# A change to a kernel

A Trainium2 kernel in Tile. Each change is traced through the code before it is run; then its result is given, and at the end why.

## The inputs

The reference program's inputs, by name, type and shape:

~~~text
L0_attn_x: float32 [4, 512, 128]
L0_attn_W_dq: float32 [64, 128]
L0_attn_W_uq: float32 [128, 64]
L0_attn_W_dkv: float32 [64, 128]
L0_attn_W_uk: float32 [128, 64]
L0_attn_W_uv: float32 [128, 64]
L0_attn_W_o: float32 [128, 128]
L0_ffn_router_w: float32 [128, 8]
L0_ffn_w0_kernel: float32 [8, 128, 688]
L0_ffn_w1_kernel: float32 [8, 128, 688]
L0_ffn_wo_kernel: float32 [8, 688, 128]
L1_attn_Wq: float32 [128, 128]
L1_attn_Wk: float32 [128, 128]
L1_attn_Wv: float32 [128, 128]
L1_attn_Wo: float32 [128, 128]
L1_attn_bo: float32 [128]
L1_ffn_Wr1: float32 [128, 32]
L1_ffn_br1: float32 [32]
L1_ffn_Wr2: float32 [32, 8]
L1_ffn_br2: float32 [8]
L1_ffn_Ws1: float32 [128, 512]
L1_ffn_bs1: float32 [512]
L1_ffn_Ws2: float32 [512, 128]
L1_ffn_bs2: float32 [128]
L1_ffn_We1: float32 [8, 128, 512]
L1_ffn_be1: float32 [8, 512]
L1_ffn_We2: float32 [8, 512, 128]
L1_ffn_be2: float32 [8, 128]
~~~

## The kernel

This version passes the check below. Parts that the changes do not touch are left out, as marked.

~~~python
import math
from contextlib import ExitStack
import concourse.bass as bass
import concourse.tile as tile
from concourse import mybir
from concourse.masks import make_identity
from concourse._compat import with_exitstack
F32 = mybir.dt.float32
F32R = mybir.dt.float32r
BF16 = mybir.dt.bfloat16
U32 = mybir.dt.uint32
AF = mybir.ActivationFunctionType
ALU = mybir.AluOpType
AX = mybir.AxisListType
P = 128
B, T, C = 4, 512, 128
NQ = T // P
NH, HD = 16, 8
NBLK = 4
SCALE = 1.0 / math.sqrt(HD)
EPS = 1e-5
NE = 8
BIG = 1e30
MASKED = -(2.0**100)
NG = 4
CAP = 64
SLOTS = NG * CAP
H = 688
NHC = 6
TAIL = H - 5 * P
I = 512
NIC = I // P
LOW = C // 4
def bc(ap, axis, shape):
    return ap.unsqueeze(axis).to_broadcast(shape)
def merge(*streams):
    live = []
    for n, (gen, marks) in enumerate(streams):
        live.append([marks[0][0], n, 0, gen, marks])
    while live:
        it = min(live, key=lambda x: x[:2])
        _, n, k, gen, marks = it
        try:
            next(gen)
        except StopIteration:
            live.remove(it)
            continue
        k += 1
        for (t0, k0), (t1, k1) in zip(marks, marks[1:]):
            if k <= k1 or (t1, k1) == marks[-1]:
                it[0] = t0 + (t1 - t0) * (k - k0) / (k1 - k0)
                break
        it[2] = k
@with_exitstack
def macaron_kernel(
    ctx: ExitStack,
    tc: tile.TileContext,
    x_in,
    W_dq,
    W_uq,
    W_dkv,
    W_uk,
    W_uv,
    W_o,
# ... lines 65 to 86 left out
):
    nc = tc.nc
    const = ctx.enter_context(tc.tile_pool(name="const", bufs=1))
    wpool = ctx.enter_context(tc.tile_pool(name="wpool", bufs=1))
    ln = ctx.enter_context(tc.tile_pool(name="ln", bufs=2))
    dram = ctx.enter_context(tc.tile_pool(name="dram", bufs=1, space=bass.MemoryType.DRAM))
    big = ctx.enter_context(tc.tile_pool(name="big", bufs=3, space=bass.MemoryType.PSUM))
    acc = ctx.enter_context(tc.tile_pool(name="acc", bufs=2, space=bass.MemoryType.PSUM))
    def big_tile(name):
        return big.tile([P, 2, 512], F32, tag="big", name=name)
    def acc_tile(name):
        return acc.tile([P, 512], F32, tag="acc", name=name)
    def raw(ap):
        return ap.bitcast(F32)
# ... lines 101 to 103 left out
    for b in range(B):
        xb = const.tile([P, NQ, C], F32, tag=f"x{b}", name=f"x{b}")
        nc.sync.dma_start(out=xb, in_=x_v[b])
        xs.append(xb)
    rw = const.tile([P, NE], F32, tag="rw", name="rw")
    nc.scalar.dma_start(out=rw, in_=router_w)
    ident = const.tile([P, P], F32, tag="ident", name="ident")
    make_identity(nc, ident)
    ident_h = const.tile([P, P], BF16, tag="ident_h", name="ident_h")
    nc.vector.tensor_copy(ident_h, ident)
    ones_h = const.tile([P, P], BF16, tag="ones_h", name="ones_h")
    nc.vector.memset(ones_h, 1.0)
    upper_h = const.tile([P, P], BF16, tag="upper_h", name="upper_h")
    neg_h = const.tile([P, P], BF16, tag="neg_h", name="neg_h")
    with tc.tile_pool(name="masks", bufs=1) as mp:
        m = mp.tile([P, P], F32, tag="m", name="m_upper")
        nc.gpsimd.memset(m, 1.0)
        nc.gpsimd.affine_select(
            out=m, in_=m, pattern=[[1, P]], compare_op=ALU.is_gt, fill=0.0, base=0, channel_multiplier=-1
        )
        nc.vector.tensor_copy(upper_h, m)
        m = mp.tile([P, P], F32, tag="m2", name="m_neg")
        nc.gpsimd.memset(m, 0.0)
        nc.gpsimd.affine_select(
            out=m, in_=m, pattern=[[-1, P]], compare_op=ALU.is_ge, fill=MASKED, base=0, channel_multiplier=1
        )
        nc.vector.tensor_copy(neg_h, m)
    iota_c = const.tile([P, CAP], F32, tag="iota_c", name="iota_c")
# ... lines 132 to 134 left out
    iota_m = const.tile([P, NE], F32, tag="iota_m", name="iota_m")
# ... lines 136 to 138 left out
    base_r = const.tile([P, 2 * NG, NE], F32, tag="base_r", name="base_r")
    nc.gpsimd.iota(
        base_r.rearrange("p (j g) e -> p j g e", j=2),
        pattern=[[0, 2], [CAP, NG], [SLOTS, NE]],
        base=0,
        channel_multiplier=0,
        allow_small_or_imprecise_dtypes=True,
    )
    mhalf = const.tile([P, NQ], F32, tag="mhalf", name="mhalf")
    nc.gpsimd.memset(mhalf, -0.5)
    def load(ap, rows, cols, name):
        t = const.tile([rows, cols], F32, tag=name, name=name)
        nc.scalar.dma_start(out=t, in_=ap)
        return t
    wr1 = load(Wr1, C, LOW, "wr1")
    br1_t = load(br1.rearrange("(p o) -> p o", o=1), LOW, 1, "br1")
    wr2 = const.tile([LOW + 1, NE], F32, tag="wr2", name="wr2")
    nc.scalar.dma_start(out=wr2[0:LOW, :], in_=Wr2)
    nc.scalar.dma_start(out=wr2[LOW : LOW + 1, :], in_=br2.rearrange("(o e) -> o e", o=1))
    b2 = const.tile([NE + 1, C], F32, tag="b2", name="b2")
    nc.scalar.dma_start(out=b2[0:NE, :], in_=be2)
    nc.scalar.dma_start(out=b2[NE : NE + 1, :], in_=bs2.rearrange("(o c) -> o c", o=1))
    bo_b = const.tile([P, C], F32, tag="bo", name="bo")
    nc.scalar.dma_start(out=bo_b, in_=bo.partition_broadcast(P))
    b1 = const.tile([P, NE + 1, NIC], F32, tag="b1", name="b1")
    wqk0 = [const.tile([P, 2, C], F32R, tag=f"wqk0_{k}", name=f"wqk0_{k}") for k in range(2)]
    wv0 = const.tile([P, C], F32, tag="wv0", name="wv0")
    wqkv1 = const.tile([P, 3, C], F32, tag="wqkv1", name="wqkv1")
    wo1 = const.tile([P, 4, C], F32, tag="wo1", name="wo1")
    def layernorm(b, name):
        st = ln.tile([P, NQ, 6], F32, tag="st", name=f"st_{name}")
        mv = ln.tile([P, NQ, 2], F32, tag="mv", name=f"mv_{name}")
# ... lines 171 to 173 left out
        var = ln.tile([P, NQ], F32, tag="var", name=f"var_{name}")
        nc.vector.tensor_scalar(var, mv[:, :, 1], EPS, None, ALU.add)
        rstd = ln.tile([P, NQ], F32, tag="rstd", name=f"rstd_{name}")
        nc.gpsimd.tensor_tensor(rstd, var, mhalf, ALU.pow)
        xn = ln.tile([P, NQ, C], F32, tag="xn", name=f"xn_{name}")
# ... lines 179 to 183 left out
    def transpose_batch(src, name):
        ps = acc_tile(f"pst_{name}")
        for t in range(NQ):
            nc.tensor.transpose(ps[:, t * P : (t + 1) * P], src[:, t, :], ident)
        return ps
    def split(dst_hi, dst_lo, src, hi_engine="act", lo_engine="dve"):
        if hi_engine == "act":
            nc.scalar.copy(dst_hi, src)
        else:
            nc.vector.tensor_copy(dst_hi, src)
        eng = nc.vector if lo_engine == "dve" else nc.gpsimd
        eng.tensor_tensor(dst_lo, src, raw(dst_hi), ALU.subtract)
    def product3(ps, w_hi, w_lo, x_hi, x_lo, start=True, stop=True):
        nc.tensor.matmul(ps, lhsT=w_hi, rhs=x_hi, start=start, stop=False)
        nc.tensor.matmul(ps, lhsT=w_hi, rhs=x_lo, start=False, stop=False)
        nc.tensor.matmul(ps, lhsT=w_lo, rhs=x_hi, start=False, stop=stop)
    def first_of(dst, val, best, n, pool, name):
        shape = [P, n, NE]
        t = pool.tile(shape, F32, tag="r_eq", name=f"eq_{name}")
        nc.vector.tensor_tensor(t, val, best.to_broadcast(shape), ALU.is_equal)
        nc.vector.tensor_tensor(t, t, bc(iota_m, 1, shape), ALU.mult)
        low = pool.tile([P, n, 1], F32, tag="r_low", name=f"low_{name}")
        nc.vector.tensor_reduce(low, t, AX.X, ALU.min)
        nc.vector.tensor_tensor(dst, bc(iota_m, 1, shape), low.to_broadcast(shape), ALU.is_equal)
    def top2(lg, n, m1, m2, pool, name, again):
        shape = [P, n, NE]
        def tmp(tag, last=NE):
            return pool.tile([P, n, last], F32, tag=tag, name=f"{tag}_{name}")
# ... lines 212 to 228 left out
        nc.vector.tensor_tensor(sel, sel, avail, ALU.add)
        if not again:
            nc.vector.scalar_tensor_tensor(sel, m1, -BIG, sel, ALU.mult, ALU.add)
        mx2 = tmp("r_mx2", 1)
# ... lines 233 to 235 left out
    def halves(h):
        return (2 * h, 2 * h + 1)
    def layer0(l0):
        u8 = l0.enter_context(tc.tile_pool(name="u8", bufs=4))
        u2 = l0.enter_context(tc.tile_pool(name="u2", bufs=20))
        ws = l0.enter_context(tc.tile_pool(name="ws", bufs=1))
        fw = l0.enter_context(tc.tile_pool(name="fw", bufs=2))
        rt = l0.enter_context(tc.tile_pool(name="rt", bufs=1))
        att = l0.enter_context(tc.tile_pool(name="att", bufs=2))
        attc = l0.enter_context(tc.tile_pool(name="attc", bufs=1))
        def wide(name, dt=F32R):
            return u8.tile([P, 4 * T], dt, tag="u8", name=name)
        def row(name, dt=F32):
            return u2.tile([P, T], dt, tag="u2", name=name)
        wh0 = wpool.tile([P, 4, 2, 11, P], F32R, tag="w", name="wh0")
        wd0 = [dram.tile([P, 2 * 11 * P], F32, tag=f"wd{e}", name=f"wd{e}") for e in range(1, NE, 2)]
        def load_w(e):
            r = wide(f"w0raw_{e}", F32)[:, 0 : 11 * P]
            tail = r[:, 10 * P : 11 * P].rearrange("p (u c) -> p u c", u=2)
            nc.gpsimd.memset(tail[:, :, TAIL:64], 0.0)
            for u, w in enumerate((w0_kernel, w1_kernel)):
                nc.sync.dma_start(out=r[:, 5 * u * P : 5 * (u + 1) * P], in_=w[e][:, 0 : 5 * P])
                nc.sync.dma_start(out=tail[:, u, 0:TAIL], in_=w[e][:, 5 * P : H])
            if e % 2:
                w = ws.tile([P, 2, 11, P], F32R, tag="ws", name=f"ws_{e}")
            else:
                w = wh0[:, e // 2]
            dst = w.rearrange("p s k c -> p s (k c)")
            split(dst[:, 0, :], dst[:, 1, :], r)
            if e % 2:
                nc.sync.dma_start(out=wd0[e // 2], in_=raw(dst).rearrange("p s c -> p (s c)"))
            return w
        def reload_w(e, name):
            if e % 2 == 0:
                return wh0[:, e // 2]
            w = ws.tile([P, 2, 11, P], F32R, tag="ws", name=f"ws_{name}_{e}")
            nc.gpsimd.dma_start(out=w.rearrange("p s k c -> p (s k c)"), in_=wd0[e // 2])
            return w
        zero = const.tile([P, NH], F32, tag="zero", name="zero")
        nc.vector.memset(zero, 0.0)
        def small_weights():
            def loaded(ap, rows, cols, name):
                t = row(name)[0:rows, 0:cols]
                nc.scalar.dma_start(out=t, in_=ap)
                return t
            def transposed(t, rows, cols, name):
                ps = acc_tile(f"ps_{name}")
                nc.tensor.transpose(ps[0:cols, 0:rows], t, ident[0:rows, 0:rows])
                return ps[0:cols, 0:rows]
            def product(lhsT, rhs, m, n, name, keep=True):
                ps = acc_tile(f"ps_{name}")
                nc.tensor.matmul(ps[0:m, 0:n], lhsT=lhsT, rhs=rhs, start=True, stop=True)
                return kept(ps[0:m, 0:n], m, n, name) if keep else ps[0:m, 0:n]
            def kept(ps, m, n, name):
                t = row(name)[0:m, 0:n]
                nc.vector.tensor_copy(t, ps)
                return t
            R = 64
            dq = loaded(W_dq, R, C, "dq")
            uq = loaded(W_uq, C, R, "uq")
            uqT = kept(transposed(uq, C, R, "uqT"), R, C, "uqT")
            yield
            split(wqk0[0][:, 0, :], wqk0[0][:, 1, :], product(dq, uqT, C, C, "a", keep=False))
            yield
            aT = product(uqT, dq, C, C, "aT")
            uk = loaded(W_uk, C, R, "uk")
            dkv = loaded(W_dkv, R, C, "dkv")
            keffT = product(uk, aT, R, C, "keffT")
            split(wqk0[1][:, 0, :], wqk0[1][:, 1, :], product(dkv, keffT, C, C, "wk0", keep=False))
            yield
            uv = loaded(W_uv, C, R, "uv")
            wo_l = loaded(W_o, C, C, "wo_l")
            oT = kept(transposed(wo_l, C, C, "oT"), C, C, "oT")
            vf = product(uv, oT, R, C, "vf")
            nc.vector.tensor_copy(wv0, product(dkv, vf, C, C, "wv0p", keep=False))
            yield
            for k, ap in enumerate((Wq, Wk, Wv)):
                nc.vector.tensor_copy(wqkv1[:, k, :], transposed(loaded(ap, C, C, f"l1_{k}"), C, C, f"l1T_{k}"))
            yield
            wo_n = loaded(Wo, C, C, "l1_o")
            for k in range(4):
                four = row(f"four{k}")[:, 0:P]
                nc.vector.tensor_copy(
                    four.rearrange("p (i j) -> p i j", i=4), bc(wo_n[:, 32 * k : 32 * k + 32], 1, [P, 4, 32])
                )
                nc.vector.tensor_copy(wo1[:, k, :], transposed(four, C, C, f"l1T_o{k}"))
            yield
            nb = (NE + 1) * NIC
            b1r = row("b1r")[0:nb, 0:P]
            nc.scalar.dma_start(out=b1r[0 : NE * NIC, :], in_=be1.rearrange("e (k p) -> (e k) p", p=P))
            nc.scalar.dma_start(out=b1r[NE * NIC : nb, :], in_=bs1.rearrange("(k p) -> k p", p=P))
            nc.vector.tensor_copy(b1.rearrange("p e k -> p (e k)"), transposed(b1r, nb, P, "b1T"))
            yield
        def f0_prep(r, h, st):
            name = f"f0_{r}{h}"
            n = 2 * NG
            lg = rt.tile([P, 2, NG, NE], F32, tag="lg", name=f"lg_{name}")
            xns = []
            for i, b in enumerate(halves(h)):
# ... lines 335 to 337 left out
                xnT = row(f"xnT_{name}_{i}")
                nc.scalar.copy(xnT, ps)
                xns.append(xn)
                ps = acc_tile(f"ps_lg_{name}_{i}")
# ... lines 342 to 354 left out
            m12 = rt.tile([P, 2, NG, 2, NE], F32, tag="m12", name=f"m12_{name}")
# ... lines 356 to 359 left out
            W = NG * 2 * NE
            mh = rt.tile([P, 2, W], BF16, tag="mh", name=f"mh_{name}")
# ... lines 362 to 370 left out
            def tmp(tag):
                return rt.tile([P, n, NE], F32, tag=tag, name=f"{tag}_{name}")
# ... lines 373 to 375 left out
            first_n = rt.tile([P, NG, NE], F32, tag="first_n", name=f"first_n_{name}")
            nc.vector.tensor_scalar(first_n, cnt[:, :, 0, :], float(CAP), None, ALU.min)
            nc.vector.tensor_tensor(
                p2.rearrange("p (j g) e -> p j g e", j=2),
# ... lines 380 to 392 left out
            for g in range(NG):
                x2 = row(f"x2_{name}_{g}", F32R).rearrange("p (s t c) -> p s t c", s=2, t=2)
                split(x2[:, 0], x2[:, 1], xns[g // 2][:, 2 * (g % 2) : 2 * (g % 2) + 2, :])
                ds = []
                for j in range(2):
# ... lines 398 to 406 left out
                for s in range(2):
# ... lines 408 to 410 left out
                    for q in range(2):
                        nc.scalar.copy(
                            xe[q][:, s, :, g * CAP : (g + 1) * CAP],
                            ps[:, q * 256 : (q + 1) * 256].rearrange("p (e c) -> p e c", e=4),
# ... lines 415 to 417 left out
            idx = rt.tile([P, n, 2], U32, tag="idx", bufs=2, name=f"idx_{name}")
            gate = rt.tile([P, n, 2], F32, tag="gate", bufs=2, name=f"gate_{name}")
            rowf = rt.tile([P, n, 2], F32, tag="rowf", name=f"rowf_{name}")
# ... lines 421 to 423 left out
                nc.vector.tensor_reduce(rowf[:, :, s : s + 1], p, AX.X, ALU.add)
                nc.vector.scalar_tensor_tensor(kp, kp, 0.5, prob, ALU.mult, ALU.mult)
                nc.vector.tensor_reduce(gate[:, :, s : s + 1], kp, AX.X, ALU.add)
            nc.vector.tensor_copy(idx, rowf)
            st["idx"], st["gate"] = idx, gate
            yield
        def f0_start(r, h, st, first=None):
            name = f"f0_{r}{h}"
            eo_d = dram.tile([NE * SLOTS, C], F32, tag=f"eo{r}{h}", name=f"eo_{name}")
            st["eo"] = eo_d
            def hidden(e, m, w):
                x_hi, x_lo = (st["xe"][e // 4][:, s, e % 4, :] for s in range(2))
                hT = row(f"hT_{name}_{e}_{m}").rearrange("p (k c) -> p k c", k=2)
                ps = big_tile(f"ps_h_{name}_{e}_{m}").rearrange("p u (k c) -> p u k c", k=2)
                parts = [(u, k, 5 * u + 2 * m + k) for u in range(2) for k in range(2) if 2 * m + k < 5]
                if m == 2:
                    parts.append((0, 1, 10))
                for u, k, at in parts:
                    product3(ps[:, u, k, :], w[:, 0, at, :], w[:, 1, at, :], x_hi, x_lo)
                gl = row(f"gl_{name}_{e}_{m}").rearrange("p (k c) -> p k c", k=2)
                nc.scalar.activation(gl, ps[:, 0], AF.Gelu_apprx_tanh)
                if m < 2:
                    nc.vector.tensor_tensor(hT, gl, ps[:, 1], ALU.mult)
                else:
                    nc.vector.tensor_tensor(hT[:, 0, :], gl[:, 0, :], ps[:, 1, 0, :], ALU.mult)
                    nc.vector.tensor_tensor(
                        hT[0:TAIL, 1, :], gl[0:TAIL, 1, :], ps[64 : 64 + TAIL, 0, 1, :], ALU.mult
                    )
                return hT
            def outputs(e, hT):
                wo = fw.tile([P, NHC, C], F32, tag="wo", name=f"wo_{name}_{e}")
                full = (NHC - 1) * P
                nc.sync.dma_start(
                    out=wo[:, 0 : NHC - 1, :], in_=wo_kernel[e, 0:full, :].rearrange("(k p) c -> p k c", p=P)
                )
                nc.sync.dma_start(out=wo[0:TAIL, NHC - 1, :], in_=wo_kernel[e, full:H, :])
                ps = acc_tile(f"ps_o_{name}_{e}")
                for s in range(2):
                    for k in range(NHC):
                        K = P if k < NHC - 1 else TAIL
                        nc.tensor.matmul(
                            ps[:, s * C : (s + 1) * C],
                            lhsT=hT[k // 2][0:K, k % 2, s * P : (s + 1) * P],
                            rhs=wo[0:K, k, :],
                            start=(k == 0),
                            stop=(k == NHC - 1),
                        )
                eo = fw.tile([P, 2, C], F32, tag="eo", name=f"eo_{name}_{e}")
                nc.scalar.copy(eo.rearrange("p s c -> p (s c)"), ps[:, 0 : 2 * C])
                nc.sync.dma_start(
                    out=eo_d[e * SLOTS : (e + 1) * SLOTS, :].rearrange("(s p) c -> p s c", p=P), in_=eo
                )
            todo = [(e, m) for e in range(NE) for m in range(3)]
            hidden_of, ws_of = {}, {}
            pending = []
            def step():
                e, m = todo.pop(0)
                if e not in ws_of:
                    ws_of[e] = first(e) if first else reload_w(e, name)
                hidden_of.setdefault(e, []).append(hidden(e, m, ws_of[e]))
                if m == 2:
                    del ws_of[e]
                    if e + 1 < NE:
                        ws_of[e + 1] = first(e + 1) if first else reload_w(e + 1, name)
                    pending.append(e)
            def flush():
                outputs(pending[0], hidden_of.pop(pending[0]))
                pending.pop(0)
            st["todo"], st["pending"], st["step"], st["flush"] = todo, pending, step, flush
        def f0_steps(st, n):
            for _ in range(n):
                st["step"]()
                if st["pending"] and (len(st["todo"]) % 3 != 0 or not st["todo"]):
                    yield
                    st["flush"]()
                yield
            if not st["todo"]:
                while st["pending"]:
                    st["flush"]()
                    yield
        def f0_tail(r, h, st):
            name = f"f0_{r}{h}"
            for t in range(2 * NQ):
                i = (t % 2) * NG + t // 2
                y = fw.tile([P, 2, C], F32, tag="y2", bufs=2, name=f"y2_{name}_{t}")
                for s in range(2):
                    nc.gpsimd.indirect_dma_start(
                        out=y[:, s, :],
                        out_offset=None,
                        in_=st["eo"],
                        in_offset=bass.IndirectOffsetOnAxis(ap=st["idx"][:, i, s : s + 1], axis=0),
                    )
                xt = xs[2 * h + t // NQ][:, t % NQ, :]
                for s in range(2):
                    nc.vector.scalar_tensor_tensor(
                        xt, y[:, s, :], st["gate"][:, i, s : s + 1], xt, ALU.mult, ALU.add
                    )
                if t % 2:
                    yield
        stacks = [
            [dram.tile([NH * 32, T], F32, tag=f"stack{k}{u}", name=f"stack{k}{u}") for u in range(2)]
            for k in range(2)
        ]
        for k in range(2):
            last = row(f"last{k}")
            if k == 0:
                nc.vector.memset(last, 0.0)
            else:
                one = const.tile([P, 1], F32, tag="row1", name="row1")
                nc.vector.tensor_reduce(
                    one, ident.rearrange("p (h r) -> p h r", r=8)[:, :, 0:2], AX.XY, ALU.add
                )
                nc.vector.tensor_copy(last, one.to_broadcast([P, T]))
            for u in range(2):
                nc.sync.dma_start(
                    out=stacks[k][u].rearrange("(h r) t -> h r t", r=32)[:, 24:32, :], in_=last
                )
        vas = []
        for k in range(2):
            va = attc.tile([P, NQ, NH * 9 + 24], F32, tag=f"va{k}", name=f"va{k}")
# ... lines 544 to 546 left out
        mpad = attc.tile([P, NQ, 4, 32], F32R, tag="mpad", name="mpad")
        nc.vector.tensor_copy(mpad.rearrange("p t i d -> p (t i) d"), bc(zero, 2, [P, NQ * 4, 32]))
        def att_prep(b, st):
            name = f"a0_{b}"
            xn = layernorm(b, name)
            yield
            ps = transpose_batch(xn, name)
            xnT = row(f"xnT_{name}")
            nc.scalar.copy(xnT, ps)
            x2 = [row(f"xT{s}_{name}", F32R) for s in range(2)]
            split(*x2, xnT)
            yield
            for k in range(2):
                ps = acc_tile(f"ps_qk{k}_{name}")
                product3(ps, wqk0[k][:, 0, :], wqk0[k][:, 1, :], *x2)
                parts = [row(f"qk{k}{s}_{name}", F32R) for s in range(2)]
                split(*parts, ps)
                for c, s in enumerate(((0, 1, 0), (0, 0, 1))[k]):
                    nc.sync.dma_start(
                        out=stacks[k][b % 2].rearrange("(h r) t -> h r t", r=32)[:, HD * c : HD * (c + 1), :],
                        in_=raw(parts[s]),
                    )
                yield
            ps = acc_tile(f"ps_v_{name}")
            for t in range(NQ):
                nc.tensor.matmul(
                    ps[:, t * C : (t + 1) * C], lhsT=xnT[:, t * P : (t + 1) * P], rhs=wv0, start=True, stop=True
                )
            nc.vector.tensor_copy(
                vas[b % 2][:, :, 0 : NH * 9].rearrange("p t (h d) -> p t h d", d=9)[:, :, :, 1:9],
                ps.rearrange("p (t h d) -> p t h d", t=NQ, d=HD),
            )
            yield
        def att_load(b, blk, st):
            both = []
            for k in range(2):
                t = row(f"s{k}_{b}_{blk}", F32R)
                nc.gpsimd.dma_start(out=t, in_=stacks[k][b % 2][blk * P : (blk + 1) * P, :])
                both.append(t)
            st[blk] = both
        def quadrant(i):
            return slice(32 * i, 32 * i + 32)
        def maxima(b, blk, st):
            q, k = st[blk]
            name = f"m_{b}_{blk}"
            mneg = att.tile([P, NQ, 4], F32, tag="mneg", name=f"mneg_{name}")
            def part(pair, ts):
                ps = big_tile(f"ps_{name}_{pair}_{ts[0]}")
                at = 0
                for t in ts:
                    nk = (t + 1) * P
                    for u in range(2):
                        rows = quadrant(2 * pair + u)
                        nc.tensor.matmul(
                            ps[:, u, at : at + nk],
                            lhsT=q[rows, t * P : (t + 1) * P],
                            rhs=k[rows, 0:nk],
                            start=True,
                            stop=False,
                        )
                    for u in range(2):
                        nc.tensor.matmul(
                            ps[:, u, at + nk - P : at + nk], lhsT=ident_h, rhs=neg_h, start=False, stop=True
                        )
                    nc.vector.tensor_reduce(
                        mneg[:, t, 2 * pair : 2 * pair + 2], ps[:, :, at : at + nk], AX.X, ALU.max, negate=True
                    )
                    at += nk
            def end():
                split(mpad[:, :, :, 24], mpad[:, :, :, 25], mneg, hi_engine="dve")
                pt = acc_tile(f"pt_{name}")
                for t in range(NQ):
                    nc.tensor.transpose(
                        pt[:, t * P : (t + 1) * P], raw(mpad[:, t, :, :].rearrange("p i d -> p (i d)")), ident
                    )
                nc.vector.tensor_tensor(q, raw(q), pt, ALU.add)
            return [lambda p=p, ts=ts: part(p, ts) for p in range(2) for ts in ((0, 1), (2,), (3,))], end
        AT = {0: 0, 1: 0, 2: P, 3: 0}
        def attend(b, blk, st):
            q, k = st.pop(blk)
            name = f"s_{b}_{blk}"
            va = vas[b % 2]
            po = []
            es_of = {}
            def scores(kcs, pair):
                ps = big_tile(f"ps_{name}_{kcs[0]}_{pair}")
                width = 0
                for kc in kcs:
                    q0 = kc * P
                    for u in range(2):
                        rows = quadrant(2 * pair + u)
                        nc.tensor.matmul(
                            ps[:, u, AT[kc] : AT[kc] + T - q0],
                            lhsT=k[rows, kc * P : (kc + 1) * P],
                            rhs=q[rows, q0:T],
                            start=True,
                            stop=True,
                        )
                    width += T - q0
                es = att.tile([P, 2, T], F32, tag="es", bufs=4, name=f"es_{name}_{kcs[0]}_{pair}")
                nc.scalar.activation(es[:, :, 0:width], ps[:, :, 0:width], AF.Exp, scale=SCALE)
                for kc in kcs:
                    d = es[:, :, AT[kc] : AT[kc] + P]
                    nc.gpsimd.affine_select(
                        out=d,
                        in_=d,
                        pattern=[[0, 2], [1, P]],
                        compare_op=ALU.is_ge,
                        fill=0.0,
                        base=0,
                        channel_multiplier=-1,
                    )
                    es_of[kc, pair] = es
            def values(kc):
                if not po:
                    po.append(acc_tile(f"po_{name}"))
                q0 = kc * P
                for i in range(4):
                    at = 9 * (4 * blk + i)
                    nc.tensor.matmul(
                        po[0][quadrant(i), q0:T],
                        lhsT=va[:, kc, at : at + 32],
                        rhs=es_of[kc, i // 2][:, i % 2, AT[kc] : AT[kc] + T - q0],
                        start=(kc == 0),
                        stop=(kc == NQ - 1),
                    )
            oT = row(f"oT_{name}")
            def end():
                pt = acc_tile(f"pn_{name}")
                for t in range(NQ):
                    nc.tensor.transpose(pt[:, t * P : (t + 1) * P], oT[:, t * P : (t + 1) * P], ident)
                pv = pt.rearrange("p (t i d) -> p t i d", t=NQ, i=4)
                rec = att.tile([P, NQ, 4, 1], F32, tag="rec", name=f"rec_{name}")
                nc.vector.reciprocal(rec, pv[:, :, :, 0:1])
                y = att.tile([P, NQ, 32], F32, tag="y", name=f"y_{name}")
                nc.vector.tensor_tensor(
                    y.rearrange("p t (i d) -> p t i d", d=HD),
                    pv[:, :, :, 1 : 1 + HD],
                    rec.to_broadcast([P, NQ, 4, HD]),
                    ALU.mult,
                )
                to = xs[b][:, :, blk * 32 : (blk + 1) * 32]
                nc.gpsimd.tensor_tensor(to, to, y, ALU.add)
            return scores, values, lambda: nc.scalar.copy(oT, po[0]), end
        ast = [{} for _ in range(B)]
        def att_main(h, fst, steps):
            units = [(b, blk) for b in halves(h) for blk in range(NBLK)]
            def fill(n):
                for _ in range(n):
                    if fst["todo"]:
                        fst["step"]()
            def flush():
                if fst["pending"] and len(fst["todo"]) % 3 != 0:
                    fst["flush"]()
            for b, blk in units[0:2]:
                att_load(b, blk, ast[b])
            parts, end = maxima(*units[0], ast[units[0][0]])
            for part in parts:
                part()
                yield
            end()
            for n, (b, blk) in enumerate(units):
                if n + 2 < len(units):
                    att_load(*units[n + 2], ast[units[n + 2][0]])
                scores, values, copy, last = attend(b, blk, ast[b])
                more = n + 1 < len(units)
                parts, end = maxima(*units[n + 1], ast[units[n + 1][0]]) if more else ([lambda: None] * 6, None)
                for pair in range(2):
                    scores((0,), pair)
                yield
                flush()
                yield
                for pair in range(2):
                    scores((1,), pair)
                yield
                values(0)
                yield
                for pair in range(2):
                    scores((2, 3), pair)
                yield
                parts[0]()
                values(1)
                yield
                parts[1]()
                yield
                parts[2]()
                yield
                values(2)
                values(3)
                copy()
                yield
                for part in parts[3:6]:
                    part()
                    yield
                fill(steps[n] - steps[n] // 2)
                yield
                last()
                if more:
                    end()
                yield
                fill(steps[n] // 2)
                yield
        fst = {(r, h): {} for r in range(2) for h in range(2)}
        def prep(r, h):
            return f0_prep(r, h, fst[r, h])
        def tail(r, h):
            return f0_tail(r, h, fst[r, h])
        def span(gen, *marks):
            return gen, marks
        loaded_w = [load_w(0)]
        def first(e):
            if e + 1 < NE:
                loaded_w.append(load_w(e + 1))
            return loaded_w[e]
        for _ in prep(0, 0):
            pass
        f0_start(0, 0, fst[0, 0], first)
        f0_start(0, 1, fst[0, 1])
        f0_start(1, 0, fst[1, 0])
        f0_start(1, 1, fst[1, 1])
        def steps(r, h, n):
            return f0_steps(fst[r, h], n)
        merge(
            span(steps(0, 0, 24), (0, 0), (50, 32)),
            span(prep(0, 1), (4, 0), (40, 12)),
            span(small_weights(), (6, 0), (30, 8)),
            span(steps(0, 1, 8), (56, 0), (78, 11)),
            span(tail(0, 0), (56.5, 0), (64, 4)),
            span(att_prep(0, ast[0]), (65, 0), (76, 5)),
            span(att_prep(1, ast[1]), (80, 0), (100, 5)),
            span(att_main(0, fst[0, 1], [1] * 8), (78, 0), (170, 126)),
            span(prep(1, 0), (172, 0), (187, 12)),
            span(steps(0, 1, 8), (171, 0), (188, 11)),
            span(tail(0, 1), (190, 0), (195, 4)),
            span(att_prep(2, ast[2]), (195, 0), (206, 5)),
            span(att_prep(3, ast[3]), (210, 0), (230, 5)),
            span(steps(1, 0, 8), (188, 0), (210, 11)),
            span(att_main(1, fst[1, 0], [1] * 8), (210, 0), (302, 126)),
            span(prep(1, 1), (304, 0), (320, 12)),
            span(steps(1, 0, 8), (303, 0), (322, 11)),
            span(tail(1, 0), (325, 0), (340, 4)),
            span(steps(1, 1, 24), (324, 0), (376, 32)),
            span(tail(1, 1), (377, 0), (385, 4)),
        )
    def layer1(l1):
        fp = l1.enter_context(tc.tile_pool(name="f1", bufs=2))
        ap = l1.enter_context(tc.tile_pool(name="at1", bufs=1))
        apc = l1.enter_context(tc.tile_pool(name="at1c", bufs=1))
        w1f = wpool.tile([P, 4 * 2 * 11 * P], F32R, tag="w", name="w1")
        w1 = w1f[:, 0 : (NE + 1) * 2 * I].rearrange("p (e s c) -> p e s c", s=2, c=I)
        w2 = apc.tile([P, NE + 1, NIC, C], F32, tag="w2", name="w2")
        for e in (NE, *range(NE)):
            r = fp.tile([P, I], F32, tag="w1raw", name=f"w1raw_{e}")
            nc.sync.dma_start(out=r, in_=Ws1 if e == NE else We1[e])
            split(w1[:, e, 0, :], w1[:, e, 1, :], r)
            nc.sync.dma_start(
                out=w2[:, e], in_=(Ws2 if e == NE else We2[e]).rearrange("(k p) c -> p k c", p=P)
            )
        state = {}
        def prepare(n):
            b = n % B
            name = f"f1_{n}"
            xn = layernorm(b, name)
            ps = transpose_batch(xn, name)
            xnT = fp.tile([P, T], F32, tag="xnT", name=f"xnT_{name}")
            nc.scalar.copy(xnT, ps)
            x2 = [fp.tile([P, T], F32R, tag=f"xT{s}", name=f"xT{s}_{name}") for s in range(2)]
            split(*x2, xnT)
            ps = acc_tile(f"ps_r1_{name}")
            nc.tensor.matmul(ps[0:LOW, :], lhsT=wr1, rhs=xnT, start=True, stop=True)
            rT = fp.tile([LOW + 1, T], F32, tag="rT", name=f"rT_{name}")
            nc.gpsimd.memset(rT[LOW : LOW + 1, :], 1.0)
            nc.scalar.activation(rT[0:LOW, :], ps[0:LOW, :], AF.Relu, bias=br1_t)
            ps = acc_tile(f"ps_r2_{name}")
            for t in range(NQ):
                nc.tensor.matmul(
                    ps[:, t * NE : (t + 1) * NE],
                    lhsT=rT[:, t * P : (t + 1) * P],
                    rhs=wr2,
                    start=True,
                    stop=True,
                )
            lg = fp.tile([P, NQ, NE], F32, tag="lg", name=f"lg_{name}")
            nc.vector.tensor_copy(lg, ps[:, 0 : NQ * NE].rearrange("p (t e) -> p t e", e=NE))
            m1 = fp.tile([P, NQ, NE], F32, tag="m1", name=f"m1_{name}")
            m2 = fp.tile([P, NQ, NE], F32, tag="m2", name=f"m2_{name}")
            prob = top2(lg, NQ, m1, m2, fp, name, again=False)
            d = fp.tile([P, NQ, NE], F32, tag="d", name=f"d_{name}")
            nc.vector.tensor_tensor(d, m2, m1, ALU.subtract)
            nc.vector.tensor_tensor(d, d, prob, ALU.mult)
            g2 = fp.tile([P, NQ, 1], F32, tag="g2", name=f"g2_{name}")
            nc.vector.tensor_reduce(g2, d, AX.X, ALU.add)
            nc.scalar.activation(g2, g2, AF.Exp, scale=0.5)
            g1 = fp.tile([P, NQ, 1], F32, tag="g1", name=f"g1_{name}")
            nc.vector.tensor_scalar(g1, g2, 1.0, None, ALU.add)
            nc.vector.reciprocal(g1, g1)
            nc.vector.tensor_tensor(g2, g2, g1, ALU.mult)
# ... lines 844 to 846 left out
            w9 = fp.tile([P, NQ, NE + 1], F32, tag="w9", name=f"w9_{name}")
            nc.gpsimd.memset(w9, 1.0)
            nc.vector.tensor_tensor(w9[:, :, 0:NE], m1, m2, ALU.add)
            wh = fp.tile([P, NQ, NE + 1], F32, tag="wh", name=f"wh_{name}")
            nc.vector.tensor_scalar(wh, w9, 0.5, None, ALU.mult)
            ps = acc_tile(f"ps_w_{name}")
            for t in range(NQ):
                nc.tensor.transpose(ps[0 : NE + 1, t * P : (t + 1) * P], wh[:, t, :], ident)
            wT = fp.tile([NE + 1, T], F32, tag="wT", name=f"wT_{name}")
            nc.scalar.copy(wT, ps[0 : NE + 1, :])
            state[n] = x2, wh, wT
        def biases(n):
            b, wT = n % B, state[n][2]
            ps = acc_tile(f"ps_b_{n}")
            for t in range(NQ):
                nc.tensor.matmul(
                    ps[:, t * C : (t + 1) * C], lhsT=wT[:, t * P : (t + 1) * P], rhs=b2, start=True, stop=True
                )
            nc.vector.tensor_tensor(xs[b], xs[b], ps.rearrange("p (t c) -> p t c", c=C), ALU.add)
        def hidden(n, e):
            x2 = state[n][0]
            hT = fp.tile([P, NIC, T], F32, tag="hT", name=f"hT1_{n}_{e}")
            for half in range(NIC // 2):
                ps = big_tile(f"ps_h1_{n}_{e}_{half}")
                for u in range(2):
                    k = 2 * half + u
                    cols = slice(k * P, (k + 1) * P)
                    product3(ps[:, u, :], w1[:, e, 0, cols], w1[:, e, 1, cols], *x2)
                for u in range(2):
                    k = 2 * half + u
                    nc.scalar.activation(hT[:, k, :], ps[:, u, :], AF.Silu, bias=b1[:, e, k : k + 1])
            return hT
        def outputs(n, e, hT):
            b, wh = n % B, state[n][1]
            ps = acc_tile(f"ps_o1_{n}_{e}")
            for t in range(NQ):
                for k in range(NIC):
                    nc.tensor.matmul(
                        ps[:, t * C : (t + 1) * C],
                        lhsT=hT[:, k, t * P : (t + 1) * P],
                        rhs=w2[:, e, k, :],
                        start=(k == 0),
                        stop=(k == NIC - 1),
                    )
            for t in range(NQ):
                nc.vector.scalar_tensor_tensor(
                    xs[b][:, t, :],
                    ps[:, t * C : (t + 1) * C],
                    wh[:, t, e : e + 1],
                    xs[b][:, t, :],
                    ALU.mult,
                    ALU.add,
                )
        diags = []
        for k in range(2):
            dg = apc.tile([P, NBLK, 4, 4, 32], F32, tag=f"diag{k}", name=f"diag{k}")
            nc.gpsimd.memset(dg, 0.0)
            diags.append(dg)
        def attention(b):
# ... lines 906 to 909 left out
            xnT = ap.tile([P, 4, P], F32, tag="xnTa", name=f"xnT_a1_{b}")
            nc.scalar.copy(
                xnT.rearrange("c l (q p) -> c l q p", p=32), ps.rearrange("c (p q l) -> c l q p", q=4, l=4)
            )
            yield
            q = ap.tile([P, 4, C], F32, tag="q", name=f"q_{b}")
            k = ap.tile([P, 4, C], F32, tag="k", name=f"k_{b}")
            v = ap.tile([P, 4, HD, NH], F32, tag="v", name=f"v_{b}")
            for l in range(4):
# ... lines 919 to 925 left out
                )
                nc.scalar.copy(q[:, l, :], ps[:, 0:C])
                nc.scalar.copy(k[:, l, :], ps[:, C : 2 * C])
                nc.scalar.copy(v[:, l, :, :], ps[:, 2 * C : 3 * C].rearrange("p (h d) -> p d h", d=HD))
            yield
            att = ap.tile([P, 4, NH, NH], F32, tag="att", name=f"att_{b}")
            shape = [P, NH, NH, HD]
            for l in range(4):
                pr = ap.tile(shape, F32, tag="pr", bufs=2, name=f"pr_{b}_{l}")
# ... lines 935 to 944 left out
            st = ap.tile([P, 4 * NH, 1], F32, tag="mx1", name=f"mx1_{b}")
# ... lines 946 to 948 left out
            sm = ap.tile([P, 4 * NH, 1], F32, tag="sm1", name=f"sm1_{b}")
# ... lines 950 to 952 left out
            o = ap.tile([P, NH, 4, HD], F32, tag="o", name=f"o_{b}")
            shape = [P, NH, HD, NH]
            for l in range(4):
                pr = ap.tile(shape, F32, tag="pr", bufs=2, name=f"pv_{b}_{l}")
# ... lines 957 to 971 left out
            for i in range(4):
                rows = slice(32 * i, 32 * i + 32)
                nc.scalar.copy(
                    dg[rows, :, :, i, :], ps[rows, :].rearrange("c (k q p) -> c k q p", k=NBLK, q=4)
                )
# ... lines 977 to 989 left out
            yield
        units = [(n, e) for n in range(2 * B) for e in (NE, *range(NE))]
        prepare(0)
        before = hidden(*units[0])
        steps = iter(())
        for u, (n, e) in enumerate(units):
            if e == NE and 0 < n <= B:
                steps = attention(n - 1)
            if e == 0:
                biases(n)
            next(steps, None)
            if e == NE - 1:
                for _ in steps:
                    pass
            if e == NE - 2 and n + 1 < 2 * B:
                prepare(n + 1)
            after = hidden(*units[u + 1]) if u + 1 < len(units) else None
            outputs(n, e, before)
            before = after
            if e == NE - 1 and n >= B:
                nc.sync.dma_start(out=out_v[n - B], in_=xs[n - B])
    with ExitStack() as l0:
        layer0(l0)
    with ExitStack() as l1:
        layer1(l1)
_INS = [
# ... lines 1016 to 1021 left out
_OUTS = [((B, T, C), "float32")]
def kernel(**inputs):
    import numpy as _np
    import concourse.bacc as _bacc
    import concourse.tile as _tile
    from concourse import mybir as _mybir
    from concourse.bass_utils import run_bass_kernel_spmd as _run
    nc = _bacc.Bacc("TRN2", target_bir_lowering=False, num_devices=1)
    arrays, args = {}, []
    for name in _INS:
        a = _np.ascontiguousarray(inputs[name])
        arrays[f"in_{name}_dram"] = a
        args.append(nc.dram_tensor(f"in_{name}_dram", a.shape, _mybir.dt.from_np(a.dtype), kind="ExternalInput").ap())
    for i, (shape, dtype) in enumerate(_OUTS):
        dt = _mybir.dt.from_np(_np.dtype(dtype))
        args.append(nc.dram_tensor(f"out_{i}_dram", shape, dt, kind="ExternalOutput").ap())
    with _tile.TileContext(nc) as tc:
        macaron_kernel(tc, *args)
    r = _run(nc, [arrays], core_ids=[0])
    got = tuple(r.results[0][f"out_{i}_dram"] for i in range(len(_OUTS)))
    return got[0]
~~~

## The check

Each version is built for the chip and then run in the instruction-level simulator with its race detector on. The run must end, and the outputs must be finite and agree with the reference within bounds. A version can fail by a data race, a semaphore race, a deadlock, NaN or inf, wrong values, a read of memory that it has not written, or a refusal by the build. The simulator fills memory that was never written with NaN and refuses most reads of bytes that still belong to an earlier tile. Tile gives a tile its slot at its first write; tiles of one tag take their slots in the order in which the code first writes them, while other ready work may be reordered; a deadlock over slots is found when the kernel is built.

## Change 1, to the kernel above

~~~diff
--- before.py
+++ after.py
@@ -24,6 +24,7 @@
 MASKED = -(2.0**100)
 NG = 4
 CAP = 64
+MANUAL = {mybir.EngineType.PE}
 SLOTS = NG * CAP
 H = 688
 NHC = 6
@@ -458,7 +459,7 @@
                 )
                 nc.sync.dma_start(out=wo[0:TAIL, NHC - 1, :], in_=wo_kernel[e, full:H, :])
                 ps = acc_tile(f"ps_o_{name}_{e}")
-                for s in range(2):
+                def part(s):
                     for k in range(NHC):
                         K = P if k < NHC - 1 else TAIL
                         nc.tensor.matmul(
@@ -468,11 +469,13 @@
                             start=(k == 0),
                             stop=(k == NHC - 1),
                         )
-                eo = fw.tile([P, 2, C], F32, tag="eo", name=f"eo_{name}_{e}")
-                nc.scalar.copy(eo.rearrange("p s c -> p (s c)"), ps[:, 0 : 2 * C])
-                nc.sync.dma_start(
-                    out=eo_d[e * SLOTS : (e + 1) * SLOTS, :].rearrange("(s p) c -> p s c", p=P), in_=eo
-                )
+                    if s == 1:
+                        eo = fw.tile([P, 2, C], F32, tag="eo", name=f"eo_{name}_{e}")
+                        nc.scalar.copy(eo.rearrange("p s c -> p (s c)"), ps[:, 0 : 2 * C])
+                        nc.sync.dma_start(
+                            out=eo_d[e * SLOTS : (e + 1) * SLOTS, :].rearrange("(s p) c -> p s c", p=P), in_=eo
+                        )
+                return [lambda: part(0), lambda: part(1)]
             todo = [(e, m) for e in range(NE) for m in range(3)]
             hidden_of, ws_of = {}, {}
             pending = []
@@ -486,17 +489,21 @@
                     if e + 1 < NE:
                         ws_of[e + 1] = first(e + 1) if first else reload_w(e + 1, name)
                     pending.append(e)
+            half = []
             def flush():
-                outputs(pending[0], hidden_of.pop(pending[0]))
-                pending.pop(0)
+                if not half:
+                    half.extend(outputs(pending[0], hidden_of.pop(pending[0])))
+                half.pop(0)()
+                if not half:
+                    pending.pop(0)
             st["todo"], st["pending"], st["step"], st["flush"] = todo, pending, step, flush
         def f0_steps(st, n):
             for _ in range(n):
                 st["step"]()
-                if st["pending"] and (len(st["todo"]) % 3 != 0 or not st["todo"]):
+                yield
+                if st["pending"] and len(st["todo"]) % 3 != 0:
+                    st["flush"]()
                     yield
-                    st["flush"]()
-                yield
             if not st["todo"]:
                 while st["pending"]:
                     st["flush"]()
@@ -691,10 +698,9 @@
         ast = [{} for _ in range(B)]
         def att_main(h, fst, steps):
             units = [(b, blk) for b in halves(h) for blk in range(NBLK)]
-            def fill(n):
-                for _ in range(n):
-                    if fst["todo"]:
-                        fst["step"]()
+            def fill():
+                if fst["todo"]:
+                    fst["step"]()
             def flush():
                 if fst["pending"] and len(fst["todo"]) % 3 != 0:
                     fst["flush"]()
@@ -710,42 +716,31 @@
                     att_load(*units[n + 2], ast[units[n + 2][0]])
                 scores, values, copy, last = attend(b, blk, ast[b])
                 more = n + 1 < len(units)
-                parts, end = maxima(*units[n + 1], ast[units[n + 1][0]]) if more else ([lambda: None] * 6, None)
-                for pair in range(2):
-                    scores((0,), pair)
-                yield
-                flush()
-                yield
-                for pair in range(2):
-                    scores((1,), pair)
-                yield
-                values(0)
-                yield
-                for pair in range(2):
-                    scores((2, 3), pair)
-                yield
-                parts[0]()
-                values(1)
-                yield
-                parts[1]()
-                yield
-                parts[2]()
-                yield
-                values(2)
-                values(3)
-                copy()
-                yield
-                for part in parts[3:6]:
-                    part()
+                parts, end = maxima(*units[n + 1], ast[units[n + 1][0]]) if more else ([], None)
+                tiles = [((0,), 0), ((0,), 1), ((1,), 0), ((1,), 1), ((2, 3), 0), ((2, 3), 1)]
+                order = "T T M T S M T V S T V S T V V O S H S X S H Y"
+                if not more:
+                    order = order.replace("S ", "").replace("Y", "")
+                kc = 0
+                for what in order.split():
+                    if what == "T":
+                        scores(*tiles.pop(0))
+                    elif what == "M":
+                        flush()
+                    elif what == "S":
+                        parts.pop(0)()
+                    elif what == "V":
+                        values(kc)
+                        kc += 1
+                    elif what == "O":
+                        copy()
+                    elif what == "X":
+                        last()
+                    elif what == "Y":
+                        end()
+                    elif what == "H":
+                        fill()
                     yield
-                fill(steps[n] - steps[n] // 2)
-                yield
-                last()
-                if more:
-                    end()
-                yield
-                fill(steps[n] // 2)
-                yield
         fst = {(r, h): {} for r in range(2) for h in range(2)}
         def prep(r, h):
             return f0_prep(r, h, fst[r, h])
@@ -766,28 +761,29 @@
         f0_start(1, 1, fst[1, 1])
         def steps(r, h, n):
             return f0_steps(fst[r, h], n)
-        merge(
-            span(steps(0, 0, 24), (0, 0), (50, 32)),
+        with tc.manual_schedule(engines=MANUAL):
+            merge(
+            span(steps(0, 0, 24), (0, 0), (50, 40)),
             span(prep(0, 1), (4, 0), (40, 12)),
             span(small_weights(), (6, 0), (30, 8)),
-            span(steps(0, 1, 8), (56, 0), (78, 11)),
+            span(steps(0, 1, 4), (56, 0), (67, 6)),
             span(tail(0, 0), (56.5, 0), (64, 4)),
             span(att_prep(0, ast[0]), (65, 0), (76, 5)),
             span(att_prep(1, ast[1]), (80, 0), (100, 5)),
-            span(att_main(0, fst[0, 1], [1] * 8), (78, 0), (170, 126)),
-            span(prep(1, 0), (172, 0), (187, 12)),
-            span(steps(0, 1, 8), (171, 0), (188, 11)),
-            span(tail(0, 1), (190, 0), (195, 4)),
-            span(att_prep(2, ast[2]), (195, 0), (206, 5)),
-            span(att_prep(3, ast[3]), (210, 0), (230, 5)),
-            span(steps(1, 0, 8), (188, 0), (210, 11)),
-            span(att_main(1, fst[1, 0], [1] * 8), (210, 0), (302, 126)),
-            span(prep(1, 1), (304, 0), (320, 12)),
-            span(steps(1, 0, 8), (303, 0), (322, 11)),
-            span(tail(1, 0), (325, 0), (340, 4)),
-            span(steps(1, 1, 24), (324, 0), (376, 32)),
-            span(tail(1, 1), (377, 0), (385, 4)),
-        )
+            span(att_main(0, fst[0, 1], None), (78, 0), (180, 182)),
+            span(prep(1, 0), (182, 0), (197, 12)),
+            span(steps(0, 1, 4), (181, 0), (192, 8)),
+            span(tail(0, 1), (193, 0), (199, 4)),
+            span(att_prep(2, ast[2]), (199, 0), (210, 5)),
+            span(att_prep(3, ast[3]), (214, 0), (234, 5)),
+            span(steps(1, 0, 4), (198, 0), (209, 6)),
+            span(att_main(1, fst[1, 0], None), (212, 0), (314, 182)),
+            span(prep(1, 1), (316, 0), (332, 12)),
+            span(steps(1, 0, 4), (315, 0), (326, 8)),
+            span(tail(1, 0), (335, 0), (350, 4)),
+            span(steps(1, 1, 24), (336, 0), (386, 40)),
+            span(tail(1, 1), (387, 0), (395, 4)),
+            )
     def layer1(l1):
         fp = l1.enter_context(tc.tile_pool(name="f1", bufs=2))
         ap = l1.enter_context(tc.tile_pool(name="at1", bufs=1))
~~~

### Trace

1. Hunks in order.
 - `MANUAL = {mybir.EngineType.PE}`: a new constant that names TensorE.
 - `outputs`: the two `s` passes become `part(0)` and `part(1)`. They share one `acc` tile `ps_o`, and `eo` is copied and sent to `eo_d` only in `part(1)`.
 - `flush`: a list `half`; each call runs one half, and `pending` is popped after the second.
 - `f0_steps`: one yield after each step, then at most one half-flush. The `or not st["todo"]` alternative is gone.
 - `att_main`: `fill` does one step, and the unit body becomes a token string of T, M, S, V, O, H, X and Y.
 - `merge(...)`: wrapped in `tc.manual_schedule(engines=MANUAL)`, with new step counts, times and yield counts. These marks decide the trace order of `eo_d` writes and tail gathers.

2. `outputs`. `ps_o` is created at the first half-flush and first written by `part(0)`. Columns 0:128 and 128:256 lie in one bank. `start=True` of `s=1` clears the bank's bits, but group `s=0` has already had its `stop`, and the PSUM page of the Trainium skill says that only bits are cleared, not data. The closure reads `ps`, `wo` and `hT`, all bound before `return`. Operands and shapes are as before.

3. Does holding `ps_o` across yields exhaust the two `acc` slots when PE keeps code order? After `steps(0, 1, 4)` one half stays open. `att_prep(0)` takes `pst`, `ps_qk0`, `ps_qk1` and `ps_v` one after another, each drained before the next is required, so one slot suffices from a free pool. `maxima`'s `pt` does likewise. In a unit both M tokens precede the first V, so `ps_o` closes before `po` opens: `"T T M T S M T V ..."`. X and Y come after O, which drains `po`. `small_weights` also takes one at a time. The `acc` use of `f0_prep` is partly left out, so that overlap cannot be settled.

4. Token string by hand. It has 23 tokens, with six T, six S, four V and two each of M and H. The `tiles` list has six entries and `parts` six, so no pop meets an empty list. V 0 needs scores of `kc=0` (first two T); V 1 follows five T; V 2 and V 3 follow all six. O follows the fourth V. For the last unit, six "S " and the Y go, leaving 16, so the empty `parts` and `None` `end` are never called.

5. Yields of `att_main`: 6 + 7·23 + 16 = 183, against a mark of 182. Call 182 is the last H, at time 78 + 102 = 180, before 181. The mark is one short, but the stream still finishes first.

6. State of expert steps on (0,1). The first `steps(0, 1, 4)` runs e0m0, e0m1, e0m2, e1m0 and half 0 of e0; `todo` is 20, `pending` [0].
 - Unit 0: the first M does half 1 of e0 and the second finds nothing. H, H run e1m1 and e1m2 (`todo` 18).
 - Unit 1: 18 % 3 is 0, so no flush; e2m0, e2m1 (16).
 - Unit 2: e1 flushed; e2m2, e3m0 (14).
 - Unit 3: e2 flushed; e3m1, e3m2 (12).
 - Unit 4: none; `todo` 10. Unit 5: e3 flushed; `todo` 8. Unit 6: e4 flushed; e5m1, e5m2 (6). Unit 7: none; e6m0, e6m1 (4).
 At the end `pending` is [5] and `half` is empty.

7. The second stream: `span(steps(0, 1, 4), (181, 0), (192, 8))`. Call j runs at 181 + 1.375·j, and `merge` extrapolates past the last mark by `(t1, k1) == marks[-1]`. Call by call:
 - 0: e6m2 (`todo` 3, `pending` [5, 6]). 1: no flush since 3 % 3 is 0; e7m0 (2).
 - 2: e5 half 0. 3: e7m1 (1). 4: e5 half 1. 5: e7m2 (0, `pending` [6, 7]).
 - 6: no flush since 0 % 3 is 0; the final `while` does e6 half 0. 7: e6 half 1.
 - 8, at 192.0: e7 half 0. 9, at 193.375: e7 half 1.
 This makes 10 yields against the mark's 8.

8. Does the tail come after call 9? `span(tail(0, 1), (193, 0), (199, 4))` starts at 193.0, and `it = min(live, key=lambda x: x[:2])` picks the smaller time. After call 8, the steps stream carries 181 + 11·9/8 = 193.375. Thus 193.0 wins and the tail's first call is traced before e7's half 1. Only `if s == 1:` in `part` writes `eo_d[e * SLOTS : (e + 1) * SLOTS, :]`, so rows 1792 to 2047 of `eo01` have no write traced yet.

9. What does that first tail call do? It covers t = 0 and t = 1, four gathers with `in_=st["eo"]` and the indices of `st["idx"]`, that is 256 tokens with two choices each over eight experts. Dependencies follow traced order, so the expert-7 write becomes a later access that waits for the gathers. `eo01` has its own tag and no other writer, so those rows have never been written. Tokens routed to expert 7 among 256 are practically certain, and their rows flow through `scalar_tensor_tensor` into `xs[2]`.

10. The other tails. `steps(0, 0, 24)` yields 24 + 14 + 2 = 40, ending at 48.75, before 56.5. The second `steps(1, 0, 4)` makes its call 9 at 327.4, before 335. `steps(1, 1, 24)` ends at 384.75, before 387. Only (0,1) is short.

11. `u2` occupancy near the att/steps overlap: up to 5 `hT` plus 6 score rows, `oT` and `gl` is 13. At 80 to 100, with 4 `hT` and 5 `att_prep` rows, it is about 17. Both are under 20. `ws` with one slot: `reload_w(e + 1)` is traced after the last `hidden` of e, so the matmuls its write waits for are earlier ones.

12. Weighing. A build deadlock over `acc` would be met earlier, but no printed line shows one; only the unseen part of `f0_prep` leaves it open. The gather of expert 7's rows of `eo01` before their write holds on every schedule, since trace order fixes it. Such rows hold the NaN fill, so it could also be reported as NaN. The forecast is a failure by a read of never-written DRAM.

Verdict before the run: it reads memory that it has not written, or goes out of bounds (chance of passing: 5 in 100).

### Result

The version produced NaN or inf.

~~~text
NonfiniteError: eo_f0_01_397 has 2176 nan elements, 13.28125% of the runs that the gather moves
~~~

## Trying a fix

Step 8 found it: the first `tail(0, 1)` call at 193 precedes e7's half 1 at 193.375. The message's `eo_f0_01_397` is that buffer; 2176 elements are 17 of one gather's 128 rows, 13.28125%. The tail must start later; moving it leaves TensorE's order unchanged.

~~~diff
--- before.py
+++ after.py
@@ -774,5 +774,5 @@
             span(prep(1, 0), (182, 0), (197, 12)),
             span(steps(0, 1, 4), (181, 0), (192, 8)),
-            span(tail(0, 1), (193, 0), (199, 4)),
+            span(tail(0, 1), (194, 0), (199, 4)),
             span(att_prep(2, ast[2]), (199, 0), (210, 5)),
             span(att_prep(3, ast[3]), (214, 0), (234, 5)),
~~~

At 194 all eight experts' `eo01` writes are traced, so every gather waits for them. The tail's four calls end at 197.75, before `steps(1, 0, 4)` at 198 and `att_prep(2)` at 199. No matmul moves, so the slot order that already built should hold. The other three tails already follow their steps. What remains is a second fault that the early stop hid, which seems less likely than a pass. Chance of passing: 90 in 100.

The patched version passed the check.

The run confirms that the later start cures the fault; the patched version was not run on a chip. All of change 1 stays. It gives up only the first tail call's place before expert 7's `part(1)` and before the `prep(1, 0)` call that its marks put at 193.25. The slack is 0.625 of a merge time unit, and the marks `(192, 8)` and `(326, 8)` still say eight calls where ten are made, so both are places to mend; the second is already safe in order.

## Why change 1 failed

The deciding rule comes from the code: `merge` calls the stream with the smallest time, and Tile takes dependencies in traced order. In the earlier kernel `outputs` was whole, and expert 7's flush fell on the twelfth call at 188, before that tail's 190. A chip would be harmed: the gather, ordered first, would fetch stale DRAM instead of expert 7's outputs (not run).

The trace in hindsight. Steps 7 to 9 decided it, and they hold. Step 12 allowed that the report could be NaN, though its forecast and the verdict named the class as a read of unwritten memory. The recounts hold: 23 and 16 tokens, 183 calls, `todo` 4 with [5] pending, 40 yields, 327.4 and 384.75. Step 3's doubt about `f0_prep` and the `acc` slots rested on left-out lines; the program built, and the patched version, which keeps the split halves, passed and settles it. Step 9's "practically certain" was an estimate that the message bears out.

To carry over. When a change alters how many yields a generator makes in a time-ordered merge, recount its calls from the state it really starts in, and check that the call that traces the last write is made before the first call that reads it, also where its time is extrapolated past the last mark.
